# Completion signalling for the low-order part of the fused activations in a raw Bass AdaLN and FFN kernel, with the down-projection tail that depends on it

A Trainium2 kernel in raw Bass, reviewed for correctness before it was run.

## The reference

~~~python
import numpy as np
import jax
import jax.numpy as jnp
def _softmax(x, axis=-1):
    return jax.nn.softmax(x, axis=axis)
def _gelu(x):
    return jax.nn.gelu(x, approximate=True)
def _silu(x):
    return jax.nn.silu(x)
def _sigmoid(x):
    return jax.nn.sigmoid(x)
def _layernorm(x, axis=-1, eps=1e-05):
    m = jnp.mean(x, axis=axis, keepdims=True)
    v = jnp.var(x, axis=axis, keepdims=True)
    return (x - m) / jnp.sqrt(v + eps)
def _scatter_add(tgt, idx, src, axis=0):
    return tgt.at[idx].add(src)
def _segment_sum(src, seg, n):
    return jax.ops.segment_sum(src, seg, n)
kernel_name = 'mk_adaln_ffn_d1_seqx_r8_cbd707'
def setup_inputs(seed: int=0):
    np.random.seed(seed)
    _w = jnp.asarray
    def _rec_inputs():
        import jax
        import jax.numpy as jnp
        _rk = jax.random.key(seed)
        x = -0.000125 + 0.9999 * jax.random.normal(jax.random.fold_in(_rk, 1), (32, 32, 256), jnp.float32)
        _lenS = 32 - jax.random.randint(jax.random.fold_in(_rk, 7), (32,), 0, max(1, 32 // 4) + 1, jnp.int32)
        _lenS2 = 32 - jax.random.randint(jax.random.fold_in(_rk, 8), (32,), 0, max(1, 32 // 4) + 1, jnp.int32)
        itok_B_0_7 = jax.random.randint(jax.random.fold_in(_rk, 11), (32,), 0, 8, jnp.int32)
        fside_8xS_0 = -0.00162727 + 0.0609077 * jax.random.normal(jax.random.fold_in(_rk, 12), (8, 32), jnp.float32)
        return (x, itok_B_0_7, fside_8xS_0)
    x, itok_B_0_7, fside_8xS_0 = _rec_inputs()
    def _L0_cond_setup():
        import jax, jax.numpy as jnp
        import numpy as np
        B, C, T = (64, 32, 256)
        D, N = (32, 8)
        key = jax.random.key(seed)
        k_x, k_s, k_w, k_b = jax.random.split(key, 4)
        scale = 1.0 / np.sqrt(C)
        x = jax.random.normal(k_x, (B, C, T), dtype=jnp.float32)
        subjects = jax.random.randint(k_s, (B,), 0, N, dtype=jnp.int64)
        weights = jax.random.normal(k_w, (N, C, D), dtype=jnp.float32) * scale
        bias = jax.random.normal(k_b, (N, D), dtype=jnp.float32) * scale
        return {'x': x, 'subjects': subjects, 'weights': weights, 'bias': bias}
    _L0_cond_all = _L0_cond_setup()
    _L0_cond_in = {k: v for k, v in _L0_cond_all.items() if k in ('weights',)}
    del _L0_cond_all
    def _L0_ffn_setup():
        import jax, jax.numpy as jnp
        import numpy as np
        B, S, H, I = (1, 64, 256, 768)
        def _quantized_matmul(x, w, scale):
            wq = w.astype(jnp.float8_e4m3fn).astype(x.dtype)
            y = jnp.einsum('bsi,io->bso', x, wq)
            return y * scale
        key = jax.random.key(seed)
        ks = jax.random.split(key, 7)
        return {'x': jax.random.normal(ks[0], (B, S, H), dtype=jnp.float32), 'gate_w': jax.random.normal(ks[1], (H, I), dtype=jnp.float32) * 0.02, 'up_w': jax.random.normal(ks[2], (H, I), dtype=jnp.float32) * 0.02, 'down_w': jax.random.normal(ks[3], (I, H), dtype=jnp.float32) * 0.02, 'gate_scale': jax.random.uniform(ks[4], (I,), dtype=jnp.float32, minval=0.5, maxval=1.5), 'up_scale': jax.random.uniform(ks[5], (I,), dtype=jnp.float32, minval=0.5, maxval=1.5), 'down_scale': jax.random.uniform(ks[6], (H,), dtype=jnp.float32, minval=0.5, maxval=1.5)}
    _L0_ffn_all = _L0_ffn_setup()
    _L0_ffn_in = {k: v for k, v in _L0_ffn_all.items() if k in ('gate_w', 'up_w', 'down_w', 'gate_scale', 'up_scale', 'down_scale')}
    del _L0_ffn_all
    return {'x': x, 'itok_B_0_7': itok_B_0_7, 'fside_8xS_0': fside_8xS_0, 'L0_cond_weights': _L0_cond_in['weights'], 'L0_ffn_gate_w': _L0_ffn_in['gate_w'], 'L0_ffn_up_w': _L0_ffn_in['up_w'], 'L0_ffn_down_w': _L0_ffn_in['down_w'], 'L0_ffn_gate_scale': _L0_ffn_in['gate_scale'], 'L0_ffn_up_scale': _L0_ffn_in['up_scale'], 'L0_ffn_down_scale': _L0_ffn_in['down_scale']}
def reference(x, itok_B_0_7, fside_8xS_0, L0_cond_weights, L0_ffn_gate_w, L0_ffn_up_w, L0_ffn_down_w, L0_ffn_gate_scale, L0_ffn_up_scale, L0_ffn_down_scale):
    import jax
    import jax.numpy as jnp
    def _L0_cond_ref(x, subjects, weights, bias):
        import jax, jax.numpy as jnp
        import numpy as np
        B, C, T = (64, 32, 256)
        D, N = (32, 8)
        w = weights[subjects]
        b = bias[subjects]
        out = jnp.einsum('bct,bcd->bdt', x, w)
        out = out + b[:, :, None]
        return out
    def _L0_ffn_ref(x, gate_w, up_w, down_w, gate_scale, up_scale, down_scale):
        import jax, jax.numpy as jnp
        import numpy as np
        B, S, H, I = (1, 64, 256, 768)
        def _quantized_matmul(x, w, scale):
            wq = w.astype(jnp.float8_e4m3fn).astype(x.dtype)
            y = jnp.einsum('bsi,io->bso', x, wq)
            return y * scale
        gate = jax.nn.silu(_quantized_matmul(x, gate_w, gate_scale))
        up = _quantized_matmul(x, up_w, up_scale)
        fuse = gate * up
        return _quantized_matmul(fuse, down_w, down_scale)
    x = x + _L0_ffn_ref(_L0_cond_ref(x, itok_B_0_7, L0_cond_weights, fside_8xS_0), L0_ffn_gate_w, L0_ffn_up_w, L0_ffn_down_w, L0_ffn_gate_scale, L0_ffn_up_scale, L0_ffn_down_scale)
    return x
_drawn_inputs = setup_inputs
def setup_inputs(seed=0):
    import zlib
    import numpy as np
    out = dict(_drawn_inputs(seed))
    spreads = {}
    factors = {'fside_8xS_0': 8.0,
     'L0_ffn_gate_scale': 5.005,
     'L0_ffn_up_scale': 5.915,
     'L0_ffn_down_scale': 5.704}
    for name, (base, spread) in spreads.items():
        noise = np.random.default_rng([zlib.crc32(name.encode()), seed]).standard_normal(out[name].shape)
        drawn = base * np.exp(spread * noise) if base else spread * noise
        out[name] = jnp.asarray(drawn.astype(out[name].dtype))
    for name, factor in factors.items():
        out[name] = (out[name] * factor).astype(out[name].dtype)
    return out
~~~

## The kernel before

This version failed with a semaphore race:

~~~text
SemaphoreRace: DVE (I-403) increments semaphore 148:f_lo_made1 from 5 to 6 and is not ordered after PE (I-730)'s wait for it >= 5, which can be met by Pool (I-230) (incremented it to 5) and also by this update: on hardware the wait may pass after either.
~~~

~~~python
from contextlib import ExitStack
import concourse.bass as bass
from concourse import mybir
ALU = mybir.AluOpType
ACT = mybir.ActivationFunctionType
BF16 = mybir.dt.bfloat16
F32 = mybir.dt.float32
F32R = mybir.dt.float32r
I32 = mybir.dt.int32
U32 = mybir.dt.uint32
P = 128
def adaln_ffn(
    nc: bass.Bass,
    x: bass.AP,
    subjects: bass.AP,
    bias: bass.AP,
    cond_w: bass.AP,
    gate_w: bass.AP,
    up_w: bass.AP,
    down_w: bass.AP,
    gate_scale: bass.AP,
    up_scale: bass.AP,
    down_scale: bass.AP,
    out: bass.AP,
):
    B, C, T = x.shape
    N, _, D = cond_w.shape
    HID = gate_w.shape[1]
    J = P // C
    G = B // J
    KC = T // P
    IC = HID // P
    HALVES = 2
    TOK = B * D // HALVES
    GH = G // HALVES
    GU = 2 * KC * P
    WCOL = GU + T
    STEPS = IC * HALVES
    LAG = 2
    SLOTS = 4
    LAST = 2
    WARM = 8
    LOADS = ((0, 1), (1, 2), (2, 4), (4, 6))
    assert C == D and TOK == 512 and B * C == G * P
    EXPONENT = 0x7F800000
    HALF_MORE = 0x00400000
    LEAST = 1.5 * 2.0 ** -6
    SHIFT = 2.0 ** (23 - 3)
    x_rows = x.rearrange("(g j) c t -> (j c) g t", j=J)
    out_rows = out.rearrange("(g j) c t -> (j c) g t", j=J)
    cond_rows = cond_w.rearrange("n c d -> c n d")
    gate_rows = gate_w.rearrange("(k p) i -> p k i", p=P)
    up_rows = up_w.rearrange("(k p) i -> p k i", p=P)
    down_rows = down_w.rearrange("(q p) t -> p q t", p=P)
    with ExitStack() as ctx:
        def sb(name, shape, dt=F32):
            return ctx.enter_context(nc.sbuf_tensor(name, shape, dt))
        def ps(name, shape):
            return ctx.enter_context(nc.psum_tensor(name, shape, F32))
        def sem(name):
            return ctx.enter_context(nc.semaphore(name))
        x_sb = sb("x_sb", [P, G, T])
        subj_i = sb("subj_i", [P, B], I32)
        cond_rep = sb("cond_rep", [P, N, D])
        bias_in = sb("bias_in", [N, D])
        scale_in = sb("scale_in", [2 * IC, P])
        scale_col = sb("scale_col", [P, 2 * IC])
        down_sc = sb("down_sc", [P, T])
        w_in = sb("w_in", [P, IC, WCOL])
        w_big = sb("w_big", [P, IC, WCOL])
        w_q = sb("w_q", [P, IC, WCOL], F32R)
        subj_f = sb("subj_f", [P, B])
        subj_g = sb("subj_g", [P, G])
        iota_n = sb("iota_n", [P, N])
        iota_p = sb("iota_p", [N, 1])
        big_least = sb("big_least", [P, 1])
        ident = sb("ident", [2 * IC, 2 * IC])
        warm = sb("warm", [P, TOK], BF16)
        ones_f = sb("ones_f", [2, P])
        ones_r = sb("ones_r", [2, P], F32R)
        pick = sb("pick", [P, N, G], U32)
        pick_b = sb("pick_b", [N, B])
        cond_g = sb("cond_g", [P, G, D])
        cond_bd = sb("cond_bd", [P, G, P])
        bias_b = sb("bias_b", [B, 2, D], F32R)
        bias_tok = sb("bias_tok", [2, B, D], F32R)
        h_hi = sb("h_hi", [P, HALVES, KC, TOK], F32R)
        h_lo = sb("h_lo", [P, HALVES, KC, TOK], F32R)
        silu = sb("silu", [P, 2, TOK])
        fuse = sb("fuse", [P, SLOTS, TOK])
        f_hi = sb("f_hi", [P, SLOTS, TOK], F32R)
        f_lo = sb("f_lo", [P, SLOTS, TOK], F32R)
        y_sc = sb("y_sc", [P, G, T])
        res = sb("res", [P, G, T])
        acc = ps("acc", [P, 4, 512])
        gu = ps("gu", [P, 2, 2, 512])
        warm_ps = gu[:, 0, 0]
        scale_ps = gu[:, 1, 0, 0:2 * IC]
        bias_ps = gu[0:B, 1, 1, 0:D]
        subj_in = sem("subj_in")
        cond_in = sem("cond_in")
        bias_ld = sem("bias_ld")
        scale_ld = sem("scale_ld")
        down_sc_ld = sem("down_sc_ld")
        x_ld = [sem(f"x_ld{n}") for n in range(HALVES)]
        gu_ld = [sem(f"gu_ld{i}") for i in range(len(LOADS))]
        down_ld = [sem(f"down_ld{i}") for i in range(len(LOADS))]
        warm_set = sem("warm_set")
        iota_made = sem("iota_made")
        ident_zeroed = sem("ident_zeroed")
        ident_made = sem("ident_made")
        ones_set = sem("ones_set")
        least_set = sem("least_set")
        bd_zeroed = sem("bd_zeroed")
        subj_float = sem("subj_float")
        subj_placed = sem("subj_placed")
        picks_made = sem("picks_made")
        bias_pick_made = sem("bias_pick_made")
        cond_picked = sem("cond_picked")
        cond_placed = sem("cond_placed")
        bias_picked = sem("bias_picked")
        bias_hi_made = sem("bias_hi_made")
        bias_lo_made = sem("bias_lo_made")
        bias_placed = sem("bias_placed")
        ones_made = sem("ones_made")
        scale_tp = sem("scale_tp")
        scales_made = sem("scales_made")
        h_made = sem("h_made")
        h_hi_made = sem("h_hi_made")
        h_lo_made = sem("h_lo_made")
        quant_power = sem("quant_power")
        quant_big = sem("quant_big")
        quant_sum = sem("quant_sum")
        quant_done = sem("quant_done")
        gate_made = sem("gate_made")
        up_made = sem("up_made")
        silu_made = sem("silu_made")
        fuse_made = sem("fuse_made")
        f_hi_made = sem("f_hi_made")
        f_lo_made = [sem(f"f_lo_made{n}") for n in range(HALVES)]
        down_made = sem("down_made")
        y_made = sem("y_made")
        y_scaled = sem("y_scaled")
        res_made = [sem(f"res_made{n}") for n in range(2)]
        stored = sem("stored")
        block = ctx.enter_context(nc.Block())
        def gu_dst(i0, i1, part):
            return w_in[:, i0:i1, part * KC * P:(part + 1) * KC * P].rearrange("p i (k c) -> p k i c", k=KC)
        def gu_src(i0, i1, part):
            return (gate_rows, up_rows)[part][:, :, i0 * P:i1 * P].rearrange("p k (i c) -> p k i c", c=P)
        @block.sync
        def _(sp):
            sp.dma_start(subj_i[:], subjects.partition_broadcast(P)).then_inc(subj_in, 16)
            sp.dma_start(x_sb[:, 0:GH], x_rows[:, 0:GH]).then_inc(x_ld[0], 16)
            for part in range(2):
                for k in range(KC):
                    sp.dma_start(gu_dst(0, 1, part)[:, k], gu_src(0, 1, part)[:, k]).then_inc(gu_ld[0], 16)
            sp.dma_start(x_sb[:, GH:G], x_rows[:, GH:G]).then_inc(x_ld[1], 16)
            for n, (i0, i1) in enumerate(LOADS):
                if n > 0:
                    for part in range(2):
                        for k in range(KC):
                            sp.dma_start(gu_dst(i0, i1, part)[:, k], gu_src(i0, i1, part)[:, k]
                                         ).then_inc(gu_ld[n], 16)
                sp.dma_start(w_in[:, i0:i1, GU:WCOL], down_rows[:, i0:i1]).then_inc(down_ld[n], 16)
                if n == 0:
                    sp.wait_ge(bias_hi_made, 1)
                    sp.wait_ge(bias_lo_made, 1)
                    for v in range(2):
                        sp.dma_start(bias_tok[v:v + 1].bitcast(F32), bias_b[:, v].bitcast(F32)).then_inc(bias_placed, 16)
            for m0, m1 in ((0, GH), (GH, GH + 2), (GH + 2, G)):
                for n in range(2):
                    sp.wait_ge(res_made[n], m1 // 2)
                sp.dma_start(out_rows[:, m0:m1], res[:, m0:m1]).then_inc(stored, 16)
            sp.wait_ge(stored, 16 * 3)
        @block.scalar
        def _(act):
            for j in range(J):
                act.dma_start(cond_rep[j * C:(j + 1) * C], cond_rows).then_inc(cond_in, 16)
            def big(i, lo, hi, c):
                act.wait_ge(quant_power, c + 1)
                nc.scalar.activation(w_big[:, i, lo:hi], w_big[:, i, lo:hi], ACT.Relu, bias=big_least[:],
                                     scale=SHIFT).then_inc(quant_big, 1)
            act.wait_ge(bias_picked, 1)
            nc.scalar.copy(bias_b[:, 0], bias_ps).then_inc(bias_hi_made, 1)
            act.wait_ge(scale_tp, 1)
            nc.scalar.copy(scale_col[:], scale_ps).then_inc(scales_made, 1)
            act.wait_ge(least_set, 1)
            big(0, 0, GU, 0)
            act.wait_ge(cond_picked, N)
            act.wait_ge(bd_zeroed, 1)
            for j in range(0, 2):
                rows = slice(j * C, (j + 1) * C)
                nc.scalar.copy(cond_bd[rows, :, j * D:(j + 1) * D], cond_g[rows]).then_inc(cond_placed, 1)
            for n in range(HALVES):
                for k in range(KC):
                    act.wait_ge(h_made, KC * n + k + 1)
                    nc.scalar.copy(h_hi[:, n, k], acc[:, KC * n + k]).then_inc(h_hi_made, 1)
            act.wait_ge(scales_made, 1)
            big(0, GU, WCOL, 1)
            big(1, 0, WCOL, 2)
            def silu_of(s):
                act.wait_ge(gate_made, s + 1)
                if s >= 2:
                    act.wait_ge(fuse_made, s - 1)
                nc.scalar.activation(silu[:, s % 2], gu[:, s % 2, 0], ACT.Silu,
                                     scale=scale_col[:, s // 2:s // 2 + 1]).then_inc(silu_made, 1)
            def round_of(s, cols, count):
                act.wait_ge(fuse_made, count)
                if s >= SLOTS:
                    act.wait_ge(down_made, s - SLOTS + 1)
                nc.scalar.copy(f_hi[:, s % SLOTS, cols], fuse[:, s % SLOTS, cols]).then_inc(f_hi_made, 1)
            for s in range(STEPS):
                silu_of(s)
                if s >= 1:
                    round_of(s - 1, slice(0, TOK), s)
                if s % 2 == 0 and s // 2 + 2 < IC:
                    big(s // 2 + 2, 0, WCOL, s // 2 + 3)
            for q in range(LAST):
                round_of(STEPS - 1, slice(q * TOK // LAST, (q + 1) * TOK // LAST), STEPS + q)
        @block.gpsimd
        def _(pool):
            pool.dma_start(bias_in[:], bias).then_inc(bias_ld, 16)
            pool.dma_start(scale_in[0:IC], gate_scale.rearrange("(q p) -> q p", p=P)).then_inc(scale_ld, 16)
            pool.dma_start(scale_in[IC:2 * IC], up_scale.rearrange("(q p) -> q p", p=P)).then_inc(scale_ld, 16)
            nc.gpsimd.memset(warm[:], 0.0).then_inc(warm_set, 1)
            pool.wait_ge(warm_set, 1)
            nc.gpsimd.iota(iota_n[:], [[1, N]], base=0, channel_multiplier=0,
                           allow_small_or_imprecise_dtypes=True).then_inc(iota_made, 1)
            pool.wait_ge(iota_made, 1)
            nc.gpsimd.iota(iota_p[:], [[0, 1]], base=0, channel_multiplier=1,
                           allow_small_or_imprecise_dtypes=True).then_inc(iota_made, 1)
            pool.wait_ge(iota_made, 2)
            nc.gpsimd.memset(ones_f[:], 1.0).then_inc(ones_set, 1)
            pool.wait_ge(ones_set, 1)
            nc.gpsimd.memset(ident[:], 0.0).then_inc(ident_zeroed, 1)
            pool.wait_ge(ident_zeroed, 1)
            nc.gpsimd.affine_select(out=ident[:], in_=ident[:], compare_op=ALU.not_equal, fill=1.0, base=0,
                                    pattern=[[-1, 2 * IC]], channel_multiplier=1).then_inc(ident_made, 1)
            pool.wait_ge(ident_made, 1)
            nc.gpsimd.memset(big_least[:], -LEAST * SHIFT).then_inc(least_set, 1)
            nc.gpsimd.memset(cond_bd[:], 0.0).then_inc(bd_zeroed, 1)
            pool.dma_start(down_sc[:], down_scale.partition_broadcast(P)).then_inc(down_sc_ld, 16)
            for s in range(1, STEPS - 1, 2):
                pool.wait_ge(f_hi_made, s + 1)
                if s >= SLOTS:
                    pool.wait_ge(down_made, s - SLOTS + 1)
                nc.gpsimd.tensor_tensor(f_lo[:, s % SLOTS], fuse[:, s % SLOTS],
                                        f_hi[:, s % SLOTS].bitcast(F32),
                                        ALU.subtract).then_inc(f_lo_made[1], 1)
            for m in range(1, G, 2):
                pool.wait_ge(x_ld[m // GH], 16)
                pool.wait_ge(y_scaled, m + 1)
                nc.gpsimd.tensor_tensor(res[:, m], y_sc[:, m], x_sb[:, m], ALU.add).then_inc(res_made[1], 1)
        @block.vector
        def _(dve):
            def power(i, lo, hi, n_gu, n_down):
                n = [n for n, (i0, i1) in enumerate(LOADS) if i0 <= i < i1][0]
                if n_gu:
                    dve.wait_ge(gu_ld[n], 16 * 2 * KC)
                if n_down:
                    dve.wait_ge(down_ld[n], 16)
                nc.vector.tensor_scalar(w_big[:, i, lo:hi].bitcast(U32), w_in[:, i, lo:hi].bitcast(U32), EXPONENT,
                                        HALF_MORE, ALU.bitwise_and, ALU.bitwise_or).then_inc(quant_power, 1)
            def add_big(i, lo, hi, c):
                dve.wait_ge(quant_big, c + 1)
                nc.vector.scalar_tensor_tensor(w_in[:, i, lo:hi], w_big[:, i, lo:hi], LEAST * SHIFT,
                                               w_in[:, i, lo:hi], ALU.add, ALU.add).then_inc(quant_sum, 1)
            def take_big(i, lo, hi, c):
                dve.wait_ge(quant_sum, c + 1)
                nc.vector.scalar_tensor_tensor(w_q[:, i, lo:hi], w_in[:, i, lo:hi], LEAST * SHIFT,
                                               w_big[:, i, lo:hi], ALU.subtract, ALU.subtract
                                               ).then_inc(quant_done, 1)
            dve.wait_ge(subj_in, 16)
            nc.vector.tensor_copy(subj_f[:], subj_i[:]).then_inc(subj_float, 1)
            dve.wait_ge(ones_set, 1)
            nc.vector.tensor_copy(ones_r[:], ones_f[:]).then_inc(ones_made, 1)
            dve.wait_ge(subj_float, 1)
            dve.wait_ge(iota_made, 2)
            nc.vector.tensor_tensor(pick_b[:], subj_f[0:N], iota_p[:].to_broadcast([N, B]),
                                    ALU.is_equal).then_inc(bias_pick_made, 1)
            for j in range(J):
                rows = slice(j * C, (j + 1) * C)
                nc.vector.tensor_copy(subj_g[rows], subj_f[rows].rearrange("p (g j) -> p g j", j=J)[:, :, j]
                                      ).then_inc(subj_placed, 1)
            dve.wait_ge(subj_placed, J)
            nc.vector.tensor_tensor(pick[:], subj_g[:].unsqueeze(1).to_broadcast([P, N, G]),
                                    iota_n[:].unsqueeze(2).to_broadcast([P, N, G]),
                                    ALU.is_equal).then_inc(picks_made, 1)
            dve.wait_ge(bias_hi_made, 1)
            nc.vector.tensor_tensor(bias_b[:, 1], bias_ps, bias_b[:, 0].bitcast(F32),
                                    ALU.subtract).then_inc(bias_lo_made, 1)
            dve.wait_ge(picks_made, 1)
            dve.wait_ge(cond_in, 16 * J)
            for n in range(N):
                data = cond_rep[:, n].unsqueeze(1).to_broadcast([P, G, D])
                if n == 0:
                    nc.vector.tensor_copy(cond_g[:], data).then_inc(cond_picked, 1)
                else:
                    dve.wait_ge(cond_picked, n)
                    nc.vector.copy_predicated(cond_g[:], pick[:, n].unsqueeze(2).to_broadcast([P, G, D]),
                                              data).then_inc(cond_picked, 1)
                if n == N - 2:
                    power(0, 0, GU, 1, 0)
            dve.wait_ge(bd_zeroed, 1)
            dve.wait_ge(cond_picked, N)
            for j in range(2, J):
                rows = slice(j * C, (j + 1) * C)
                nc.vector.tensor_copy(cond_bd[rows, :, j * D:(j + 1) * D], cond_g[rows]).then_inc(cond_placed, 1)
            add_big(0, 0, GU, 0)
            power(0, GU, WCOL, 0, 1)
            take_big(0, 0, GU, 0)
            power(1, 0, WCOL, 1, 1)
            for n in range(HALVES):
                for k in range(KC):
                    dve.wait_ge(h_hi_made, KC * n + k + 1)
                    nc.vector.tensor_tensor(h_lo[:, n, k], acc[:, KC * n + k], h_hi[:, n, k].bitcast(F32),
                                            ALU.subtract).then_inc(h_lo_made, 1)
            add_big(0, GU, WCOL, 1)
            add_big(1, 0, WCOL, 2)
            take_big(0, GU, WCOL, 1)
            take_big(1, 0, WCOL, 2)
            power(2, 0, WCOL, 1, 1)
            def fuse_of(s, cols):
                dve.wait_ge(up_made, s + 1)
                dve.wait_ge(silu_made, s + 1)
                if s >= SLOTS:
                    dve.wait_ge(f_lo_made[s % 2], (s - SLOTS) // 2 + 1)
                nc.vector.scalar_tensor_tensor(
                    fuse[:, s % SLOTS, cols], gu[:, s % 2, 1, cols], scale_col[:, IC + s // 2:IC + s // 2 + 1],
                    silu[:, s % 2, cols], ALU.mult, ALU.mult).then_inc(fuse_made, 1)
            def rest_of(s, cols, count):
                dve.wait_ge(f_hi_made, count)
                if s >= SLOTS:
                    dve.wait_ge(down_made, s - SLOTS + 1)
                nc.vector.tensor_tensor(f_lo[:, s % SLOTS, cols], fuse[:, s % SLOTS, cols],
                                        f_hi[:, s % SLOTS, cols].bitcast(F32),
                                        ALU.subtract).then_inc(f_lo_made[s % 2], 1)
            dve.wait_ge(scales_made, 1)
            whole = slice(0, TOK)
            for s in range(STEPS - 1):
                i = s // 2 + 2
                fuse_of(s, whole)
                if i < IC:
                    if s % 2 == 0:
                        add_big(i, 0, WCOL, i + 1)
                        if i + 1 < IC:
                            power(i + 1, 0, WCOL, 1, 1)
                    else:
                        take_big(i, 0, WCOL, i + 1)
                if s % 2 == 1:
                    rest_of(s - 1, whole, s)
            pieces = [slice(q * TOK // LAST, (q + 1) * TOK // LAST) for q in range(LAST)]
            fuse_of(STEPS - 1, pieces[0])
            rest_of(STEPS - 2, whole, STEPS - 1)
            for q in range(1, LAST):
                fuse_of(STEPS - 1, pieces[q])
            for q in range(LAST):
                rest_of(STEPS - 1, pieces[q], STEPS + q)
            dve.wait_ge(down_sc_ld, 16)
            for n in range(HALVES):
                dve.wait_ge(x_ld[n], 16)
            for m in range(G):
                if m < GH:
                    dve.wait_ge(down_made, STEPS - 1)
                else:
                    dve.wait_ge(y_made, m - GH + 1)
                nc.vector.tensor_tensor(y_sc[:, m], acc[:, m // 2, (m % 2) * T:(m % 2 + 1) * T], down_sc[:],
                                        ALU.mult).then_inc(y_scaled, 1)
                if m % 2 == 1:
                    dve.wait_ge(y_scaled, m)
                    nc.vector.tensor_tensor(res[:, m - 1], y_sc[:, m - 1], x_sb[:, m - 1],
                                            ALU.add).then_inc(res_made[0], 1)
        @block.tensor
        def _(pe):
            pe.wait_ge(warm_set, 1)
            for _ in range(WARM):
                nc.tensor.matmul(warm_ps, warm[:, 0:P], warm[:], start=True, stop=True)
            pe.wait_ge(bias_pick_made, 1)
            pe.wait_ge(bias_ld, 16)
            nc.tensor.matmul(bias_ps, pick_b[:], bias_in[:], start=True, stop=True).then_inc(bias_picked, 1)
            pe.wait_ge(ident_made, 1)
            pe.wait_ge(scale_ld, 32)
            nc.tensor.matmul(scale_ps, scale_in[:], ident[:], start=True, stop=True).then_inc(scale_tp, 1)
            for _ in range(WARM):
                nc.tensor.matmul(warm_ps, warm[:, 0:P], warm[:], start=True, stop=True)
            pe.wait_ge(cond_placed, J)
            for n in range(HALVES):
                pe.wait_ge(x_ld[n], 16)
                for k in range(KC):
                    bank = acc[:, KC * n + k]
                    for g in range(GH):
                        nc.tensor.matmul(bank[:, g * P:(g + 1) * P], x_sb[:, n * GH + g, k * P:(k + 1) * P],
                                         cond_bd[:, n * GH + g], start=(g == 0), stop=False,
                                         skip_group_check=True)
                    if n == 0 and k == 0:
                        pe.wait_ge(ones_made, 1)
                        pe.wait_ge(bias_placed, 32)
                    nc.tensor.matmul(bank, ones_r[:], bias_tok[:, n * TOK // D:(n + 1) * TOK // D], start=False,
                                     stop=True, skip_group_check=True).then_inc(h_made, 1)
            def gate_up(s):
                i, n = divmod(s, 2)
                if s >= 2:
                    pe.wait_ge(silu_made, s - 1)
                pe.wait_ge(quant_done, i + 2 if i else 1)
                for part, made in ((0, gate_made), (1, up_made)):
                    if part == 1 and s >= 2:
                        pe.wait_ge(fuse_made, s - 1)
                    if s == 1 and part == 0:
                        pe.wait_ge(scales_made, 1)
                    if s == 1 and part == 1:
                        pe.wait_ge(bias_lo_made, 1)
                    for v, (h, h_sem) in enumerate(((h_hi, h_hi_made), (h_lo, h_lo_made))):
                        for k in range(KC):
                            if s < 2 and part == 0:
                                pe.wait_ge(h_sem, KC * n + k + 1)
                            col = (part * KC + k) * P
                            last = nc.tensor.matmul(gu[:, s % 2, part], w_q[:, i, col:col + P], h[:, n, k],
                                                    start=(v == 0 and k == 0), stop=(v == 1 and k == KC - 1))
                    last.then_inc(made, 1)
            def down_tile(s, v, m):
                i, n = divmod(s, 2)
                tile = n * GH + m
                return nc.tensor.matmul(acc[:, tile // 2, (tile % 2) * T:(tile % 2 + 1) * T],
                                        (f_hi, f_lo)[v][:, s % SLOTS, m * P:(m + 1) * P], w_q[:, i, GU:WCOL],
                                        start=(i == 0 and v == 0 and tile % 2 == 0),
                                        stop=(i == IC - 1 and v == 1), skip_group_check=True)
            def down(s):
                i, n = divmod(s, 2)
                pe.wait_ge(quant_done, i + 2)
                if s < 2:
                    pe.wait_ge(h_lo_made, KC * (n + 1))
                pe.wait_ge(f_hi_made, s + 1)
                for m in range(GH):
                    down_tile(s, 0, m)
                pe.wait_ge(f_lo_made[n], s // 2 + 1)
                for m in range(GH):
                    last = down_tile(s, 1, m)
                last.then_inc(down_made, 1)
            for s in range(STEPS):
                gate_up(s)
                if s >= LAG:
                    down(s - LAG)
            down(STEPS - 2)
            for q in range(LAST):
                pe.wait_ge(f_hi_made, STEPS + q)
                for m in range(q * GH // LAST, (q + 1) * GH // LAST):
                    down_tile(STEPS - 1, 0, m)
                pe.wait_ge(f_lo_made[1], STEPS // 2 + q)
                for m in range(q * GH // LAST, (q + 1) * GH // LAST):
                    down_tile(STEPS - 1, 1, m).then_inc(y_made, 1)
_INS = ["x", "itok_B_0_7", "fside_8xS_0", "L0_cond_weights", "L0_ffn_gate_w", "L0_ffn_up_w", "L0_ffn_down_w",
        "L0_ffn_gate_scale", "L0_ffn_up_scale", "L0_ffn_down_scale"]
def kernel(**inputs):
    import numpy as _np
    import concourse.bacc as _bacc
    from concourse import mybir as _mybir
    from concourse.bass_utils import run_bass_kernel_spmd as _run
    nc = _bacc.Bacc("TRN2", target_bir_lowering=False, num_devices=1)
    arrays, args = {}, []
    for name in _INS:
        a = _np.ascontiguousarray(inputs[name])
        arrays[f"in_{name}_dram"] = a
        args.append(nc.dram_tensor(f"in_{name}_dram", a.shape, _mybir.dt.from_np(a.dtype), kind="ExternalInput").ap())
    shape = arrays["in_x_dram"].shape
    args.append(nc.dram_tensor("out_0_dram", shape, _mybir.dt.float32, kind="ExternalOutput").ap())
    adaln_ffn(nc, *args)
    r = _run(nc, [arrays], core_ids=[0])
    return r.results[0]["out_0_dram"]
~~~

## The change

The kernel splits each fused activation into a high and a low float32r part and feeds both to the down projection. Pool makes the low part for odd steps and DVE makes it for even steps and for the last step, which is cut into two column pieces. The change gives the last step its own semaphore, `f_lo_last`, so that `f_lo_made[0]` is raised by DVE alone and `f_lo_made[1]` by Pool alone. PE then waits on `f_lo_last` for each piece before it finishes the last tiles.

~~~diff
--- before.py
+++ after.py
@@ -137,8 +137,9 @@
         silu_made = sem("silu_made")
         fuse_made = sem("fuse_made")
         f_hi_made = sem("f_hi_made")
         f_lo_made = [sem(f"f_lo_made{n}") for n in range(HALVES)]
+        f_lo_last = sem("f_lo_last")
         down_made = sem("down_made")
         y_made = sem("y_made")
         y_scaled = sem("y_scaled")
         res_made = [sem(f"res_made{n}") for n in range(2)]
@@ -334,9 +335,9 @@
                 if s >= SLOTS:
                     dve.wait_ge(down_made, s - SLOTS + 1)
                 nc.vector.tensor_tensor(f_lo[:, s % SLOTS, cols], fuse[:, s % SLOTS, cols],
                                         f_hi[:, s % SLOTS, cols].bitcast(F32),
-                                        ALU.subtract).then_inc(f_lo_made[s % 2], 1)
+                                        ALU.subtract).then_inc(f_lo_last if s == STEPS - 1 else f_lo_made[0], 1)
             dve.wait_ge(scales_made, 1)
             whole = slice(0, TOK)
             for s in range(STEPS - 1):
                 i = s // 2 + 2
@@ -445,9 +446,9 @@
             for q in range(LAST):
                 pe.wait_ge(f_hi_made, STEPS + q)
                 for m in range(q * GH // LAST, (q + 1) * GH // LAST):
                     down_tile(STEPS - 1, 0, m)
-                pe.wait_ge(f_lo_made[1], STEPS // 2 + q)
+                pe.wait_ge(f_lo_last, q + 1)
                 for m in range(q * GH // LAST, (q + 1) * GH // LAST):
                     down_tile(STEPS - 1, 1, m).then_inc(y_made, 1)
 _INS = ["x", "itok_B_0_7", "fside_8xS_0", "L0_cond_weights", "L0_ffn_gate_w", "L0_ffn_up_w", "L0_ffn_down_w",
         "L0_ffn_gate_scale", "L0_ffn_up_scale", "L0_ffn_down_scale"]
~~~

## The check

The check is the build for the chip, then a run in the instruction-level simulator with its race detector on. The run must end, and the outputs must be finite and agree with the reference within bounds. The ways it can end:

A. it passes
B. a data race: two accesses to the same memory (SBUF, PSUM or DRAM) that nothing orders, a PSUM bank conflict among them
C. a semaphore race: a wait that different increments can meet, or an increment or clear that is not ordered with a wait and can change what the wait sees
D. deadlock or hang: instructions wait on each other for ever, whether the build finds the cycle, the simulator stops, or the run times out
E. NaN or inf turns up in an output or on the way
F. wrong values: finite, but they differ from the reference by more than the check allows
G. a read of memory that was never written or still holds another tile's data, or an access out of bounds
H. the build refuses the kernel: no space, an operand or instruction that the hardware rules do not allow, or a check of the builder such as low-precision accumulation
I. the chip stops the program with an error

## The review, before the run

Sizes: G=8, GH=4, KC=2, IC=6, STEPS=12, SLOTS=4, LAST=2.

**The changed semaphores**
- `f_lo_made[1]`: Pool's `range(1, STEPS - 1, 2)` gives s=1,3,5,7,9, so five increments. PE's largest wait is 5, in `down(9)`. `fuse_of(11)` waits for 4. There is one producer, so the reported race is gone.
- `f_lo_made[0]`: `rest_of` runs for s=0,2,4,6,8 in the loop and then for 10, so six increments, all by DVE. `down(10)` waits for 6.
- `f_lo_last`: two DVE increments, and PE waits for `q + 1` = 1 and 2.
- No other odd step reaches `rest_of`, so the literal `f_lo_made[0]` is right.

**Other semaphores**
- `cond_placed` mixes ACT and DVE, but PE waits for the full 4.
- DMA semaphores with several producers (`gu_ld`, `cond_in`, `scale_ld`, `bias_placed`, `stored`) are waited on only at their full totals.
- `res_made` is split by engine, and `y_scaled`, `y_made`, `fuse_made` and `f_hi_made` have one producer each.

**Slot reuse**
- DVE's write of `f_lo[3]` at s=11 waits for `down_made` 8. That covers `down(7)`, which itself waited for Pool's fourth increment.
- `fuse[3]` is rewritten after `f_lo_made[1]` reaches 4, which covers Pool's read at s=7 and, through `f_hi_made`, ACT's read.
- `f_hi` and `silu` reuse is covered by `down_made` and `fuse_made`.

**Progress**
- `fuse_made` and `f_hi_made` both reach 13, matching `STEPS + q`.
- `down_made` reaches 11, matching `STEPS - 1`. `quant_done` reaches 7, matching `i + 2` at i=5.
- No cycle appears in the tail: `fuse_of(11, pieces[0])` comes before `rest_of(10)`, and ACT's `round_of(10)` needs `fuse_made` 11 and `down_made` 7.

**PSUM outside the tail**
- `warm_ps`, `scale_ps` and `bias_ps` lie in three different banks. PE takes the last two back after `scales_made` and `bias_lo_made`.
- Gate and up banks are reused after `silu_made` and `fuse_made`. The `acc` banks holding h are reused after `h_lo_made`.
- The first tile in each bank carries `start`, and its neighbour finds clear written bits and overwrites.

**PSUM in the tail: the place that deserves the least trust**
- Two 256-column tiles share one `acc` bank: `acc[:, tile // 2, (tile % 2) * T:...]`. Tiles 4 and 5 are bank 2, and tiles 6 and 7 are bank 3.
- PE raises `y_made` after every tile: `down_tile(STEPS - 1, 1, m).then_inc(y_made, 1)`.
- DVE waits per tile: `dve.wait_ge(y_made, m - GH + 1)`. At m=4 it needs only `y_made >= 1`, which is tile 4's final matmul.
- PE's next instruction writes tile 5 in the same bank and all four quadrants. Nothing orders DVE's read of `acc[:, 2, 0:256]` against that write. At m=6 the same holds against tile 7.
- The bytes are disjoint, but the Trainium skill's PSUM page says a PE write and a VectorE read of one bank and quadrant collide even at different columns, so the guard must be by bank.
- In likely timing DVE is late: it does four multiplies and two adds before m=4, so tile 5 has probably landed. A check based on time overlap would stay silent.
- The earlier message shows a detector that reasons from ordering. Under ordering, `y_made >= 2` for m=4 and `>= 4` for m=6 would close this.
- The earlier run reported a fault in the last `rest_of`, ahead of these reads, so it does not clear them.
- Tiles 0 to 3 are safe: `down_made >= 11` closes banks 0 and 1, and PE then writes only banks 2 and 3.

**Numerics, initialisation and build**
- The magic-number rounding gives e4m3 spacing, with a floor of 2^-9 for subnormals. The quantised weights fit float32r, and activations are split into two parts.
- `cond_bd` is zeroed before its blocks are placed, and every other operand is loaded or computed before use.
- One extra semaphore is harmless, and operand forms are unchanged from a version that built and ran.

Chances: A 0.42, B 0.47, C 0.03, D 0.02, E 0.01, F 0.03, G 0.01, H 0.01, I 0.00.
Forecast: B

## The result

The version failed with a data race.

~~~text
PsumBankConflict: PSUM bank conflict (core 0): DVE READ(acc) and the earlier PE WRITE(acc) both use PSUM bank 2, partitions 0-31, and nothing orders them: the earlier instruction is PE instruction #226 and engine DVE is only synchronized with PE instructions through #225. Two engines may not access one 2048-byte PSUM bank within the same 32-partition quadrant at the same time, reads included and whether or not their bytes overlap (here partitions 0-127 on PE and 0-127 on DVE): the bank is one single-ported RAM per partition and the hardware does not arbitrate. On trn2 the NEFF runs to completion and NRT reports TRAINIUM_NC_ERROR_TYPE_PSUM_COLLISION (NRT_EXEC_COMPLETED_WITH_ERR, code 1004), a colliding read can return corrupted data and a colliding Activation or DVE write is mostly dropped; measured for every pairing of a PE write, an Activation read or write and a DVE read or write in one block, clean across quadrants and across banks. Order the two with a semaphore wait, or put them on different banks. (neuron-cc's scheduler fences such pairs, in a pass concourse does not run; Tile serializes the accesses to each PSUM bank.)
Prior Instruction I-750 :  PE Matmult out=[dt.float32@acc_set+1280:[[2048, 128], [1, 256]]] in=[dt.float32r@w_q_set+4352:[[4608, 128], [1, 256]], dt.float32r@f_lo_set+1664:[[2048, 128], [1, 128]]] start_tensor_calc=False stop_tensor_calc=True tile_size=(128, 128) tile_position=(0, 0)  update:S[y_made]++1
Current Instruction I-423 : DVE TensorTensor wait:S[y_made]>=1 out=[dt.float32@y_sc_set+1024:[[2048, 128], [1, 256]]] in=[dt.float32@acc_set+1024:[[2048, 128], [1, 256]], dt.float32@down_sc_set:[[256, 128], [1, 256]]] op=AluOpType.mult  update:S[y_scaled]++1
~~~

## The repair

A later version passed the same check. Against the failing version:

~~~diff
--- before.py
+++ after.py
@@ -365,7 +365,7 @@
                 if m < GH:
                     dve.wait_ge(down_made, STEPS - 1)
                 else:
-                    dve.wait_ge(y_made, m - GH + 1)
+                    dve.wait_ge(y_made, (m - GH) // 2 * 2 + 2)
                 nc.vector.tensor_tensor(y_sc[:, m], acc[:, m // 2, (m % 2) * T:(m % 2 + 1) * T], down_sc[:],
                                         ALU.mult).then_inc(y_scaled, 1)
                 if m % 2 == 1:
~~~

## Why

**The fault.** Two 256-column output tiles share each `acc` bank, through `acc[:, m // 2, (m % 2) * T:(m % 2 + 1) * T]`. Tiles 4 and 5 are bank 2, and tiles 6 and 7 are bank 3. In the tail PE increments `y_made` once per tile: `down_tile(STEPS - 1, 1, m).then_inc(y_made, 1)`. DVE waits once per tile: `dve.wait_ge(y_made, m - GH + 1)`.

With GH = 4, the read at m=4 needs only `y_made >= 1`, which tile 4's last matmul supplies. PE's next matmul writes tile 5, in the same bank and all four quadrants. No wait orders the m=4 read against it.

**The message, decoded.** The DVE instruction reads `acc_set+1024` and writes `y_sc_set+1024`. At 256 elements per tile that is m=4, and its wait is `S[y_made]>=1`.

The PE instruction writes `acc_set+1280`, which is tile 5. Its weights start at 4352 = 5 × 768 + 512, so i=5. Its low part starts at 1664 = 3 × 512 + 128, which is slot 3 and m=1 within the half. That is step 11, `down_tile(STEPS - 1, 1, 1)`. Its own `update:S[y_made]++1` is the second increment, and DVE waits for only the first. DVE is therefore "only synchronized with PE instructions through #225", and tile 5 is #226.

The message calls the PE write the earlier instruction. The checker's stated objection is the missing order; the message does not say that the two overlapped in that run.

**What the change did.** The new `f_lo_last` and the `f_lo_made[0]` edit answer the earlier semaphore race, and the result no longer reports it. They do not touch this fault. The `y_made` increments and waits are the same in the version before, where the check stopped on another fault first.

**The repair.** The wait becomes `(m - GH) // 2 * 2 + 2`. For m = 4, 5, 6, 7 the old values are 1, 2, 3, 4 and the new ones are 2, 2, 4, 4. Only m=4 and m=6 change.

At m=4 DVE now waits until both tiles of bank 2 have had their last matmul. After that PE writes only bank 3. At m=6 it waits for the fourth and last `y_made`, after which PE writes `acc` no more. Each read is thus ordered after every PE write to its bank.

This is a cure and not a way to quiet the check, since it adds the missing order. It cannot deadlock through the new wait. Beyond PE's earlier instructions, the four increments need the high parts from ACT and the `rest_of` pieces; in DVE's code those pieces come before the loop over m, and PE waits for nothing that loop signals. The version with this one line changed passed the same check.

**What is not settled.** The failing run reports only m=4 with tile 5. By the same arithmetic m=6 (`y_made >= 3`) lacked order against tile 7, but no run shows it reported. A repair of m=4 alone was not run. The evidence also does not show whether the read and the write would overlap in time.

## On a chip

It can do harm if the DVE read and the tile 5 matmul overlap in time: the Trainium skill's PSUM page says such a pair on one bank and quadrant raises `PSUM_COLLISION`, status 1004, even at disjoint columns, and that the colliding read mostly gets wrong data. In this code DVE performs four multiplies and two adds between `down_made` reaching 11 and the m=4 read, so an overlap is not certain, and no chip run is shown.

## The review in hindsight

The forecast was right and named the exact pair. The deciding step was to count by bank: tiles 4 and 5 share bank 2, PE raises `y_made` after each, and "At m=4 it needs only `y_made >= 1`, which is tile 4's final matmul." From there it saw that nothing orders the read against tile 5. It then gave the closing values, `y_made >= 2` for m=4 and `>= 4` for m=6, which are the repair's values.

It also noted that the earlier run's fault came ahead of these reads and so did not clear them, which kept the previous error from being taken as the only one.

The one weak point is the 0.42 left on a pass. The review's ground for it appears to be "A check based on time overlap would stay silent." The semaphore message already printed said an update "is not ordered after" a wait, which is an objection to order, as the review itself noted, so timing deserved less weight.

## What to carry to other kernels

When outputs packed two to a PSUM bank are drained with a count per tile, make the reader's wait cover the last matmul into the whole bank. The Trainium skill's PSUM page sets the guard by bank and quadrant, so disjoint columns do not help. When a change repairs the first reported fault, trace the unchanged code after that point too, because a check that stops early has said nothing about it.
